# A change to a kernel

A Trainium2 kernel in raw Bass. Each change is traced through the code before it is run; then its result is given, and at the end why.

## The inputs

The reference program's inputs, by name, type and shape:

~~~text
r_x: float32 [1024, 2048]
ids: int32 [1024, 4]
tbl_0: float32 [1000000, 4]
tbl_1: float32 [10000, 4]
tbl_2: float32 [10000, 4]
tbl_3: float32 [100000, 4]
W_top1: float32 [2560, 512]
b_top1: float32 [512]
W_top2: float32 [512, 256]
b_top2: float32 [256]
W_top3: float32 [256, 1]
L0_rec_er_W1: float32 [2048, 2048]
L0_rec_er_b1: float32 [2048]
L0_rec_er_g1: float32 [2048]
L0_rec_er_be1: float32 [2048]
L0_rec_er_W2: float32 [2048, 2048]
L0_rec_er_b2: float32 [2048]
L0_rec_ei_W1: float32 [2048, 2048]
L0_rec_ei_b1: float32 [2048]
L0_rec_ei_g1: float32 [2048]
L0_rec_ei_be1: float32 [2048]
L0_rec_ei_W2: float32 [2048, 2048]
L0_rec_ei_b2: float32 [2048]
L0_rec_Wq_r: float32 [512, 512]
L0_rec_bq_r: float32 [512]
L0_rec_Wq_i: float32 [512, 512]
L0_rec_bq_i: float32 [512]
L0_rec_Wk_r: float32 [512, 512]
L0_rec_bk_r: float32 [512]
L0_rec_Wk_i: float32 [512, 512]
L0_rec_bk_i: float32 [512]
L0_rec_Wv_r: float32 [512, 512]
L0_rec_bv_r: float32 [512]
L0_rec_Wv_i: float32 [512, 512]
L0_rec_bv_i: float32 [512]
L0_rec_Wo_r: float32 [512, 512]
L0_rec_bo_r: float32 [512]
L0_rec_Wo_i: float32 [512, 512]
L0_rec_bo_i: float32 [512]
L0_rec_int_Wr: float32 [4, 512, 512]
L0_rec_int_Wi: float32 [4, 512, 512]
L0_rec_meas_Mr: float32 [512, 512]
L0_rec_meas_Mi: float32 [512, 512]
L0_rec_post_W: float32 [512, 512]
L0_rec_post_b: float32 [512]
L0_rec_post_g: float32 [512]
L0_rec_post_be: float32 [512]
~~~

## The kernel

This version passes the check below. Parts that the changes do not touch are left out, as marked.

~~~python
from contextlib import ExitStack
import concourse.bass as bass
import concourse.mybir as mybir
F32 = mybir.dt.float32
F32R = mybir.dt.float32r
BF16 = mybir.dt.bfloat16
U32 = mybir.dt.uint32
ACT = mybir.ActivationFunctionType
ALU = mybir.AluOpType
AX = mybir.AxisListType
P = 128
TOK = 1024
IN, HID, D, N, OUT = 2048, 2048, 512, 4, 512
# ... lines 14 to 18 left out
W = 512
TT = TOK // P
# ... lines 21 to 24 left out
CHUNKS_A = 2 * HID // W + 1
# ... lines 26 to 30 left out
COL_PG = COL_BC + 8 * KD
COL_PBE = COL_PG + KD
# ... lines 33 to 78 left out
def phase_first_layers(nc, g):
    s = Stage(nc, "a")
    XRAW = 4
    with s.ctx:
# ... lines 83 to 88 left out
        bias = s.sb("bias", [P, CHUNKS_A * W])
# ... lines 90 to 105 left out
        def _(sp):
            sp.dma_start(bias[:, :], g.row1.rearrange("c n -> (c n)").partition_broadcast(P)).then_inc(bias_in, 16)
# ... lines 108 to 138 left out
        def _(dve):
# ... lines 140 to 143 left out
            def evacuate(c):
                for t in range(TT):
# ... lines 146 to 148 left out
                    dve.tensor_tensor(hst[:, t, :], g.ps[:, t, :], bias[:, bass.ts(c, W)],
                                      ALU.add).then_inc(bank_read, 1)
# ... lines 151 to 192 left out
def phase_second_layers(nc, g):
# ... lines 194 to 197 left out
    with s.ctx:
# ... lines 199 to 238 left out
        def _(pool):
# ... lines 240 to 247 left out
            for br in range(2):
# ... lines 249 to 253 left out
                with pool.Fori(0, KD) as k:
                    for pair in range(2):
                        for half in range(2):
                            for h, t, done, sent in ((0, shi, s_hi, st_hi), (1, slo, s_split, st_lo)):
                                pool.wait_ge(done, br * (4 * CH) + k * 8 + (4 * pair + 2 * half + 2 + 4 * h))
                                dst = g.s_scr.rearrange(
                                        "e h c p k n b -> p e h c k (n b)")[
                                    :, br:br + 1, h, half * (W // GB):(half + 1) * (W // GB), bass.ds(k, 1),
                                    2 * pair * GB:2 * pair * GB + 2 * GB]
# ... lines 263 to 269 left out
        def _(act):
# ... lines 271 to 275 left out
            def s_high(br, c):
                for b in range(4):
# ... lines 278 to 281 left out
                    act.activation(shi[:, b // 2, :, b % 2, :], acc[b].rearrange("p (g b) -> p g b", b=GB), ACT.Identity,
                                   bias=b2[:, b % 2:b % 2 + 1]).then_inc(s_hi, 1)
# ... lines 284 to 287 left out
            act.activation(rstd[:, :], mv[:, :, 1], ACT.Sqrt, bias=g.eps_ln[:, :]).then_inc(std_done, 1)
            for br in range(2):
                for j in range(ST):
                    w_high(br * CH, j)
                    for k in (2 * j, 2 * j + 1):
# ... lines 293 to 296 left out
                        act.activation(gf[:, k % 2, :], g.ps[:, 2 * (k % 2):2 * (k % 2) + 2, :].rearrange("p a n -> p (a n)"),
                                       ACT.Gelu, bias=gain_shift(br, 1, k),
                                       scale=gain_shift(br, 0, k)).then_inc(gelu_done, 1)
# ... lines 300 to 314 left out
        def _(dve):
# ... lines 316 to 322 left out
            def s_low(br, c):
                chunk_bias(br * CH + c)
                dve.wait_ge(b2_ready, br * CH + (c + 1))
                for b in range(4):
# ... lines 327 to 329 left out
                    dve.scalar_tensor_tensor(out=slo[:, b // 2, :, b % 2, :],
                                             in0=acc[b].rearrange("p (g b) -> p g b", b=GB),
                                             scalar=b2[:, b % 2:b % 2 + 1],
                                             in1=shi[:, b // 2, :, b % 2, :].bitcast(F32), op0=ALU.add,
# ... lines 334 to 425 left out
def phase_attention(nc, g):
# ... lines 427 to 430 left out
    GH = NG * 2
    NP = 8 * KD
    TR = 6
    M_Q, M_K, M_V, M_O = 0, 2, 4, 6
    with s.ctx:
# ... lines 436 to 447 left out
        mag = s.sb("mag", [P, KD, GH, N])
# ... lines 449 to 468 left out
        summed = s.sem("summed")
        masked = s.sem("masked")
        picked = s.sem("picked")
        mag_done = s.sem("mag_done")
# ... lines 473 to 552 left out
        def _(act):
            def q_evac(b, m):
# ... lines 555 to 557 left out
                for e in range(2):
                    for h in range(2):
                        ins = act.activation(qs[half(e), m % 2, h, :], b_q[half(h), e * C:(e + 1) * C], ACT.Identity,
                                             bias=bcol(M_Q + e, m, half(h)))
                    ins.then_inc(q_read, 1)
            def square(b, m):
                for h in range(2):
                    act.wait_ge(scored, b * 8 + (2 * m + h + 1))
                    if not isinstance(b, int) or 4 * b + m >= 1:
                        act.wait_ge(summed, b * 4 + m)
                    act.activation(sq[:, h, :], b_sc[:, h, :], ACT.Square).then_inc(squared, 1)
# ... lines 569 to 573 left out
            def o_high(b, m):
# ... lines 575 to 577 left out
                for e in range(2):
                    for h in range(2):
                        x = COL_BVH + 2 * m + h
                        ins = act.activation(ohi[half(h), m, e, :], b_pm[half(e), h * C:(h + 1) * C], ACT.Identity,
                                             bias=g.cols[half(e), x:x + 1])
# ... lines 583 to 589 left out
            def magnitude(b):
# ... lines 591 to 593 left out
                act.activation(mag[:, :, :, :], mg2[:, :, :, :], ACT.Sqrt, scale=1.0 / HD,
                               bias=g.tiny_hd[:, :]).then_inc(mag_done, 1)
# ... lines 596 to 600 left out
            def a_high(b, m):
                act.wait_ge(wo_full, b * 4 + (m + 1))
                act.wait_ge(stored[m % 2], b * 128 + 64 * (m // 2 + 1))
                for e in range(2):
                    act.activation(by_state(ahi[:, m % 2, e, :]), by_group(b_vo[:, m % 2, e * C:(e + 1) * C]), ACT.Identity,
                                   bias=bcol(M_O + e, m)).then_inc(a_hi, 1)
# ... lines 607 to 643 left out
        def _(dve):
            def k_evac(b, m):
# ... lines 646 to 648 left out
                for h in range(2):
                    for e, part, at_half, sign in K_PARTS:
                        ins = dve.tensor_scalar(ks[half(at_half), m % 2, h, part, :], b_k[half(h), m % 2, e * C:(e + 1) * C],
                                                bcol(M_K + e, m, half(h)), float(sign), ALU.add, ALU.mult)
                    ins.then_inc(k_read[h], 1)
            def pick(b, m):
# ... lines 655 to 658 left out
                dve.tensor_tensor(m2[:, :].rearrange("p (h c) -> p h c", h=2), sqv[:, 0], sqv[:, 1], ALU.add).then_inc(summed, 1)
                sqv = m2[:, :].rearrange("p (g c) -> p g c", g=GH)
                mask = g.mask[:, :, :].rearrange("p n b -> p (n b)").unsqueeze(1).to_broadcast([P, GH, P])
                dve.wait_ge(summed, b * 4 + (m + 1))
                dve.tensor_tensor(sqv, sqv, mask, ALU.mult).then_inc(masked, 1)
                dve.wait_ge(masked, b * 4 + (m + 1))
                if not isinstance(b, int) or b >= 1:
                    dve.wait_ge(mag_done, b)
                dve.tensor_reduce(mg2[:, m, :, :].rearrange("p g n -> p (g n)"),
                                  m2[:, :].rearrange("p (x b) -> p x b", b=GB), AX.X, ALU.add).then_inc(picked, 1)
            def shift(b):
                dve.wait_ge(mag_done, b + 1)
                if not isinstance(b, int) or b >= 1:
                    dve.wait_ge(dif_done, b)
                dve.tensor_reduce(top[:, :, :].rearrange("p k g -> p (k g)"),
                                  mag[:, :, :, :].rearrange("p k g n -> p (k g) n"), AX.X, ALU.max).then_inc(top_done, 1)
                dve.wait_ge(top_done, b + 1)
                dve.tensor_tensor(dif[:, :, :, :].rearrange("p k g n -> p (k g) n"),
                                  mag[:, :, :, :].rearrange("p k g n -> p (k g) n"),
                                  top[:, :, :].rearrange("p k g -> p (k g)").unsqueeze(2).to_broadcast([P, KD * GH, N]),
                                  ALU.subtract).then_inc(dif_done, 1)
            def total(b):
                dve.wait_ge(exp_done, b + 1)
                dve.tensor_reduce(tot[:, :, :].rearrange("p k g -> p (k g)"),
                                  ex[:, :, :, :].rearrange("p k g n -> p (k g) n"), AX.X, ALU.add).then_inc(tot_done, 1)
# ... lines 684 to 697 left out
            def o_low(b, m):
                dve.wait_ge(o_hi, b * 8 + (2 * m + 2))
                for e in range(2):
                    for h in range(2):
                        ins = dve.scalar_tensor_tensor(
                            out=olo[half(h), m, e, :], in0=b_pm[half(e), h * C:(h + 1) * C],
                            scalar=bcol(M_V + e, m, half(h)), in1=ohi[half(h), m, e, :].bitcast(F32),
                            op0=ALU.add, op1=ALU.subtract)
                    ins.then_inc(o_split, 1)
            def a_low(b, m):
                dve.wait_ge(stored[m % 2], b * 128 + 64 * (m // 2 + 1))
                dve.wait_ge(a_hi, b * 8 + (2 * m + 2))
                for e in range(2):
                    for gr in range(NG):
                        ins = dve.scalar_tensor_tensor(
                            out=by_state(alo[:, m % 2, e, :])[:, gr], in0=by_group(b_vo[:, m % 2, e * C:(e + 1) * C])[:, gr],
                            scalar=bcol(M_O + e, m), in1=by_state(ahi[:, m % 2, e, :].bitcast(F32))[:, gr],
                            op0=ALU.add, op1=ALU.subtract)
# ... lines 716 to 863 left out
def phase_finish(nc, g):
# ... lines 865 to 868 left out
    LEAST = 1e-34
    FLOOR = 2e-38
    HELPED = [(0, 1)]
    WEIGHED = {(0, 1): 0, (0, 2): 1, (0, 3): 1, (1, 2): 2, (1, 3): 2, (2, 3): 2}
    TAKES = sum(WEIGHED[p] for p in HELPED)
    STEPS = 2 + 1 + 6 + 2 * (6 - len(HELPED)) + 3 + sum(WEIGHED.values()) - TAKES
    W_MR, W_MI, W_POST, W_T1, W_T2 = 0, KD, 2 * KD, 3 * KD, 4 * KD
    with s.ctx:
# ... lines 877 to 884 left out
        sqi = s.sb("sqi", [P, 2, W])
        mag = s.sb("mag", [P, N, W])
        inv = s.sb("inv", [P, N, W])
        cs = s.sb("cs", [P, 2, N, W])
        zero = s.sb("zero", [P, N, W], BF16)
# ... lines 890 to 897 left out
        k01 = s.sb("k01", [P, 2])
# ... lines 899 to 912 left out
        z = sqi[:, 0, :]
        yt, yj = sqi[:, 1, 0:TOP2], sqi[:, 1, TOP2:]
# ... lines 915 to 921 left out
        emb_in = s.sem("emb_in")
        k_made = s.sem("k_made")
        a_loaded = [s.sem(f"a_loaded{i}") for i in range(2)]
        negated = s.sem("negated")
        multiplied = s.sem("multiplied")
        squared = s.sem("squared")
        summed = s.sem("summed")
        mag_done = s.sem("mag_done")
        seeded = s.sem("seeded")
# ... lines 931 to 978 left out
        def zeroth(t):
            return isinstance(t, int) and t == 0
        def done_units(t, n):
            return t * N + (N + n + 1)
        def p_of(i, j):
            return pc[:, 0, :] if (i, j) in HELPED else tt[:, 0, :]
        @block.sync
        def _(sp):
            def load(t, n):
                if not zeroth(t) or n >= 2:
                    sp.wait_ge(multiplied, t * 8 + (2 * n - 2))
                for half in range(P // BT):
                    src = g.a_scr[bass.ds(t * (P // BT) + half, 1), n].rearrange("o p v k t -> p (o v k) t")
                    sp.dma_start(ax[:, n % 2, :, :, half * BT:(half + 1) * BT].bitcast(F32).rearrange(
                        "p v k t -> p (v k) t"), src).then_inc(a_loaded[n % 2], 16)
            def piece(i):
                if i >= TR:
                    sp.wait_ge(w_split, i - TR + 1)
                sp.dma_start(wraw[:, i % NP, :], g.w_pieces[PC_INT + i]).then_inc(w_loaded[i % TR], 16)
            def store(t):
                sp.wait_ge(scaled, t + 1)
                sp.dma_start(g.sup_scr[bass.ds(t, 1)].rearrange("o p a n -> p (o a n)"),
                             sup[:, :, :].rearrange("p a n -> p (a n)")).then_inc(stored, 16)
            def sup_back(t):
                sp.wait_ge(stored, 16 * (t + 1))
                if t >= 2:
                    sp.wait_ge(s_turned, 2 * (t - 1))
                sp.dma_start(e_sup[t % 2].rearrange("p a k x -> p (a k x)"),
                             g.sup_scr[t].rearrange("p a n -> p (a n)")).then_inc(sup_in[t % 2], 16)
            def top_x(t):
                if t >= 2:
                    sp.wait_ge(r_turned, t - 1)
                sp.dma_start(tx[t % 2], g.h_scr[CHUNKS_A - 1, t]).then_inc(tx_in[t % 2], 16)
            sp.dma_start(ids[:, :, :], g.ids.rearrange("(t p) f -> p t f", p=P)).then_inc(ids_in, 16)
            load(0, 0)
            for i in range(NP):
                piece(i)
                if i == 2 * KD:
                    load(0, 1)
            load(0, 2)
            load(0, 3)
            for n in range(N):
                load(1, n)
            with sp.Fori(2, LAST) as t:
                for n in range(N):
                    load(t, n)
                store(t - 2)
            for n in range(3):
                load(LAST, n)
            for i in range(NP, NP + 2 * KD):
                piece(i)
            load(LAST, 3)
            store(LAST - 2)
            sp.wait_ge(multiplied, LAST * 8 + 6)
            sup_back(0)
            for i in range(NP + 2 * KD, NP + 4 * KD):
                piece(i)
            top_x(0)
            top_x(1)
            sp.dma_start(row, g.row2.rearrange("o n -> (o n)").partition_broadcast(P)).then_inc(row_in, 16)
            sp.wait_ge(multiplied, LAST * 8 + 8)
            sup_back(1)
            sup_back(2)
            for i in range(NP + 4 * KD, NP + N_TOP):
                piece(i)
            store(LAST - 1)
            sup_back(3)
            sup_back(4)
            sup_back(5)
            top_x(2)
            store(LAST)
            sup_back(6)
            top_x(3)
            sup_back(7)
            for t in range(4, TT):
                top_x(t)
            done = g.out.rearrange("(t p) o -> p (t o)", p=P)
            sp.wait_ge(y_done, LAST)
            sp.dma_start(done[:, 0:LAST], y[:, 0:LAST], allow_slow_non_contiguous=True).then_inc(out_done, 16)
            sp.wait_ge(y_done, TT)
            sp.dma_start(done[:, LAST:TT], y[:, LAST:TT], allow_slow_non_contiguous=True).then_inc(out_done, 16)
            sp.wait_ge(out_done, 32)
        @block.gpsimd
# ... lines 1062 to 1068 stand in the diff
                    pool.tensor_tensor(cs[:, :, 2:4, :], cs[:, :, 0:2, :], cs[:, :, 2:4, :], ALU.add).then_inc(folded, 1)
                else:
                    pool.wait_ge(folded, t * 2 + 1)
                    pool.wait_ge(stored, t * 16)
                    pool.tensor_tensor(sup[:, :, :], cs[:, :, 2, :], cs[:, :, 3, :], ALU.add).then_inc(folded, 1)
            def cosine(t, i, j):
                x = HELPED.index((i, j))
                pool.wait_ge(unit, done_units(t, j))
                if (i, j) == (0, 1):
                    if not zeroth(t):
                        if TAKES:
                            pool.wait_ge(taken, t * TAKES)
                        pool.wait_ge(w_begun, t * N)
                elif (i, j) == (0, 2):
                    pool.wait_ge(w_begun, t * N + 2)
                else:
                    pool.wait_ge(taken, t * TAKES + 1)
                    pool.wait_ge(w_begun, t * N + 3)
                for part in range(2):
                    pool.tensor_tensor(pc[:, part, :], cs[:, part, i, :], cs[:, part, j, :], ALU.mult).then_inc(helped, 1)
                pool.wait_ge(helped, t * (3 * len(HELPED)) + (3 * x + 2))
                pool.tensor_tensor(pc[:, 0, :], pc[:, 0, :], pc[:, 1, :], ALU.add).then_inc(helped, 1)
# ... lines 1091 to 1104 stand in the diff
            pool.wait_ge(ids_in, 16)
            for t in range(TT):
                for f, tbl in enumerate((g.tbl_0, g.tbl_1, g.tbl_2, g.tbl_3)):
                    pool.indirect_dma_start(
                        out=emb[:, t, f * N:(f + 1) * N], out_offset=None, in_=tbl,
                        in_offset=bass.IndirectOffsetOnAxis(ap=ids[:, t, f:f + 1].bitcast(U32), axis=0)).then_inc(emb_in, 16)
            body(0, True)
            body(1, False)
            with pool.Fori(2, TT) as t:
                body(t, False)
            fold(LAST, 0)
            fold(LAST, 1)
        @block.scalar
        def _(act):
            def pieces(i0, i1):
                for i in range(i0, i1):
                    act.wait_ge(w_loaded[i % TR], 16 * (i // TR + 1))
                    act.activation(whi[:, i % NP, :], wraw[:, i % NP, :], ACT.Copy).then_inc(w_hi, 1)
            def negate(t, n):
                act.wait_ge(a_loaded[n % 2], t * 64 + (n // 2) * 32 + 32)
                if not zeroth(t) or n >= 2:
                    act.wait_ge(multiplied, t * 8 + (2 * n - 2))
                for h in range(2):
                    act.activation(ng[:, n % 2, h, :, :], f32(ax[:, n % 2, 2 + h, :, :]), ACT.Copy,
                                   scale=-1.0).then_inc(negated, 1)
            def squares(t, n):
                act.wait_ge(multiplied, t * 8 + (2 * n + 2))
                if not zeroth(t):
# ... lines 1133 to 1153 stand in the diff
                act.wait_ge(st_in, t + 1)
                act.wait_ge(p_made, t * 3 + j)
                act.wait_ge(unit, done_units(t, j))
                for a, b in ((i, j), (j, i)) if j == 1 else ((i, j),):
                    act.activation(inv[:, b, :], p_of(i, j), ACT.Identity, scale=st[:, a * N + b:a * N + b + 1],
                                   bias=st[:, b * N + b:b * N + b + 1]).then_inc(w_begun, 1)
            def length(t):
                act.wait_ge(folded, t * 2 + 2)
                if isinstance(t, int) and t == LAST:
                    junk = cs[:, 0, 0:2, :]
                else:
                    junk = sqi[:, :, :]
                    act.wait_ge(newton, t + 2)
                act.activation(junk, sup[:, :, :], ACT.Square, accum_out=nrm[:, 0:1]).then_inc(len_done, 1)
                act.wait_ge(len_done, t * 2 + 1)
                act.activation(nrm[:, 1:2], nrm[:, 0:1], ACT.Sqrt, bias=g.tiny[:, :]).then_inc(len_done, 1)
            def scale(t):
                act.wait_ge(len_inv, t + 1)
                act.activation(sup[:, :, :], sup[:, :, :], ACT.Copy, scale=nrm[:, 2:3]).then_inc(scaled, 1)
            def body(t, first):
                squares(t, 0)
                magnitude(t, 0)
# ... lines 1176 to 1197 stand in the diff
                    if t >= 2:
                        act.wait_ge(measured, 2 * (t - 1))
                    hi = turned(t, x if sign > 0 else 2)[0]
                    act.activation(hi, g.ps[:, B_SUP + x, :], ACT.Copy, scale=float(sign)).then_inc(s_hi, 1)
            def square_m(t, part):
                act.wait_ge(measured, 2 * t + part + 1)
                if t >= 1:
                    act.wait_ge(m_summed, t)
                act.activation(sqm[:, part, :], g.ps[:, B_M + part, :], ACT.Square).then_inc(m_squared, 1)
            def amplitude(t):
                act.wait_ge(m_summed, t + 1)
                act.activation(amp, amp, ACT.Sqrt).then_inc(amp_done, 1)
            def amp_high(t):
                act.wait_ge(a_turned, t + 1)
                if t >= 1:
                    act.wait_ge(posted, t)
                act.activation(ahi, g.ps[:, B_POST, :], ACT.Copy).then_inc(a_hi, 1)
            def deviation(t):
                act.wait_ge(u_step, t * 3 + 2)
                act.activation(usd[:, 0:1], umv[:, 1:2], ACT.Sqrt, bias=g.eps_ln[:, :]).then_inc(sd_done, 1)
            def gelu(t):
                act.wait_ge(z_turned, t + 1)
                if t >= 1:
                    act.wait_ge(z_split, t)
                else:
                    act.wait_ge(newton, TT)
                for k in range(KD):
                    act.activation(z[:, k * P:(k + 1) * P], g.ps[:, B_TOP1, k * P:(k + 1) * P], ACT.Gelu,
                                   bias=g.cols[:, COL_PBE + k:COL_PBE + k + 1],
                                   scale=g.cols[:, COL_PG + k:COL_PG + k + 1]).then_inc(z_done, 1)
                act.wait_ge(z_done, t * KD + KD)
                if t >= 1:
                    act.wait_ge(top1, t)
                act.activation(zhi, z, ACT.Copy).then_inc(z_hi, 1)
            def relu(t):
                act.wait_ge(r_turned, t + 1)
                if t >= 1:
                    act.wait_ge(top2, t)
                act.activation(rhi, g.ps[:, B_TOP2, :], ACT.Relu).then_inc(r_hi, 1)
            negate(0, 0)
            pieces(0, 3 * KD)
            negate(0, 1)
            pieces(3 * KD, NP)
            act.wait_ge(k_made, 2)
            negate(0, 2)
            body(0, True)
            with act.Fori(1, LAST) as t:
                body(t, False)
            t = LAST
            squares(t, 0)
            magnitude(t, 0)
            negate(t, 3)
            squares(t, 1)
            magnitude(t, 1)
            pieces(NP, NP + KD)
            squares(t, 2)
            magnitude(t, 2)
            pieces(NP + KD, NP + 2 * KD)
            squares(t, 3)
            sup_high(0)
            magnitude(t, 3)
            seed(t)
            strengths(t)
            begin(t, 0, 1)
            length(t - 1)
            square_m(0, 0)
            begin(t, 0, 2)
            scale(t - 1)
            sup_high(1)
            begin(t, 0, 3)
            pieces(NP + 2 * KD, NP + 3 * KD)
            square_m(0, 1)
            amplitude(0)
            for e in range(1, TT + 3):
                if e == 4:
                    length(LAST)
                if e < TT:
                    square_m(e, 0)
                if e + 1 < TT:
                    sup_high(e + 1)
                if e - 1 < TT:
                    amp_high(e - 1)
                if 0 <= e - 2 < TT:
                    gelu(e - 2)
                if 0 <= e - 3 < TT:
                    relu(e - 3)
                if e == 1:
                    pieces(NP + 3 * KD, NP + N_TOP)
                if e == 4:
                    scale(LAST)
                if e < TT:
                    square_m(e, 1)
                    amplitude(e)
                if e - 1 < TT:
                    deviation(e - 1)
        @block.vector
        def _(dve):
            def pieces(i0, i1):
                for i in range(i0, i1):
                    dve.wait_ge(w_hi, i + 1)
                    dve.tensor_tensor(wlo[:, i % NP, :], wraw[:, i % NP, :], f32(whi[:, i % NP, :]),
                                      ALU.subtract).then_inc(w_split, 1)
            def inverse_length(b):
                dve.wait_ge(len_done, b * 2 + 2)
                dve.reciprocal(nrm[:, 2:3], nrm[:, 1:2]).then_inc(len_inv, 1)
            class Tile:
                def __init__(self, t, first):
                    self.t, self.first, self.done, self.takes = t, first, 0, 0
                def link(self, ins):
                    ins.then_inc(chain, 1)
                    self.done += 1
                    dve.wait_ge(chain, self.t * STEPS + self.done)
                def invert(self, n):
                    dve.wait_ge(mag_done, self.t * N + (n + 1))
                    if not self.first and n == 0:
# ... lines 1313 to 1319 stand in the diff
                                             op0=ALU.add, op1=ALU.mult).then_inc(newton, 1)
                    dve.wait_ge(newton, self.t + 1)
                def unit_vector(self, n):
                    if not self.first and n % 2 == 0:
                        dve.wait_ge(folded, self.t * 2 - (1 - n // 2))
                    dve.tensor_tensor(cs[:, :, n, :], g.ps[:, 2 * n:2 * n + 2, :],
                                      inv[:, n, :].unsqueeze(1).to_broadcast([P, 2, W]), ALU.mult).then_inc(unit, 1)
                def pair(self, i, j):
                    t, p = self.t, p_of(i, j)
                    self.link(dve.tensor_tensor(zz[:, :], zero[:, i, :], zero[:, j, :], ALU.add))
                    if (i, j) in HELPED:
                        dve.wait_ge(helped, t * (3 * len(HELPED)) + 3 * (HELPED.index((i, j)) + 1))
                    else:
                        dve.wait_ge(unit, done_units(t, j))
                        if (i, j) != (0, 2):
                            dve.wait_ge(w_begun, t * N + (3 if i == 0 else 4))
                        self.link(dve.tensor_tensor(tt[:, :, :], cs[:, :, i, :], cs[:, :, j, :], ALU.mult))
                        self.link(dve.tensor_tensor(p, p, tt[:, 1, :], ALU.add))
                    ins = dve.tensor_tensor(p, p, zz[:, :], ALU.add)
                    if i == 0:
                        ins.then_inc(p_made, 1)
                        dve.wait_ge(p_made, t * 3 + j)
                    else:
                        self.link(ins)
                def weigh(self, i, j, a, b):
                    dve.wait_ge(st_in, self.t + 1)
                    ins = dve.scalar_tensor_tensor(out=inv[:, b, :], in0=p_of(i, j),
                                                   scalar=st[:, a * N + b:a * N + b + 1],
                                                   in1=inv[:, b, :], op0=ALU.mult, op1=ALU.add)
                    if (i, j) in HELPED:
                        ins.then_inc(taken, 1)
                        self.takes += 1
                        dve.wait_ge(taken, self.t * TAKES + self.takes)
                    else:
                        self.link(ins)
# ... lines 1355 to 1366 stand in the diff
                    self.weigh(0, 2, 2, 0)
                def pairs_03(self):
                    self.pair(0, 3)
                    self.weigh(0, 3, 3, 0)
                    self.rescale(0, 1)
                def pairs_12(self):
                    self.pair(1, 2)
                    dve.wait_ge(w_begun, self.t * N + 3)
                    self.weigh(1, 2, 2, 1)
                    self.weigh(1, 2, 1, 2)
                def pairs_13(self):
                    self.pair(1, 3)
                    self.weigh(1, 3, 3, 1)
                    self.weigh(1, 3, 1, 3)
                    self.rescale(1, 2)
                def pairs_23(self):
                    self.pair(2, 3)
                    self.weigh(2, 3, 3, 2)
                    self.weigh(2, 3, 2, 3)
                    self.rescale(2, 4)
                def product(self):
                    dve.wait_ge(rescaled, self.t * 3 + 3)
                    dve.tensor_tensor(cs[:, :, :, :], cs[:, :, :, :], inv[:, :, :].unsqueeze(1).to_broadcast([P, 2, N, W]),
                                      ALU.mult).then_inc(weighed, 1)
# ... lines 1391 to 1400 stand in the diff
                tile.pairs_03()
                tile.pairs_12()
                tile.pairs_13()
                tile.pairs_23()
                tile.product()
            def sup_low(t):
                for x, sign in ((0, 1), (1, 1), (1, -1)):
                    hi, lo = turned(t, x if sign > 0 else 2)
                    dve.wait_ge(s_hi, t * 3 + (1 if x == 0 else 3))
                    if sign > 0:
                        ins = dve.tensor_tensor(lo, g.ps[:, B_SUP + x, :], f32(hi), ALU.subtract)
                    else:
                        ins = dve.scalar_tensor_tensor(out=lo, in0=g.ps[:, B_SUP + x, :], scalar=-1.0, in1=f32(hi),
                                                       op0=ALU.mult, op1=ALU.subtract)
                    ins.then_inc(s_split, 1)
            def sum_m(t):
                dve.wait_ge(m_squared, t * 2 + 2)
                if t >= 1:
                    dve.wait_ge(a_turned, t)
                dve.tensor_tensor(amp, sqm[:, 0, :], sqm[:, 1, :], ALU.add).then_inc(m_summed, 1)
            def amp_low(t):
                dve.wait_ge(a_hi, t + 1)
                dve.tensor_tensor(alo, g.ps[:, B_POST, :], f32(ahi), ALU.subtract).then_inc(a_split, 1)
            def normalise(t):
                dve.wait_ge(posted, t + 1)
                if t >= 1:
                    dve.wait_ge(z_turned, t)
                dve.tensor_tensor(u, g.ps[:, B_POST, :], row[:, 0:W], ALU.add).then_inc(u_read, 1)
                dve.wait_ge(u_read, t + 1)
                dve.bn_stats(ust[:, :], u).then_inc(u_step, 1)
                dve.wait_ge(u_step, t * 3 + 1)
                dve.bn_aggr(umv[:, :], ust[:, :]).then_inc(u_step, 1)
                dve.wait_ge(sd_done, t + 1)
                dve.reciprocal(usd[:, 1:2], usd[:, 0:1]).then_inc(u_step, 1)
                dve.wait_ge(u_step, t * 3 + 3)
                dve.tensor_scalar(u, u, umv[:, 0:1], usd[:, 1:2], ALU.subtract, ALU.mult).then_inc(u_ready, 1)
            def z_low(t):
                dve.wait_ge(z_hi, t + 1)
                dve.tensor_tensor(zlo, z, f32(zhi), ALU.subtract).then_inc(z_split, 1)
            def add_rx(t):
                dve.wait_ge(tx_in[t % 2], 16 * (t // 2 + 1))
                dve.wait_ge(top1, t + 1)
                dve.tensor_tensor(tx[t % 2], g.ps[:, B_TOP1, :], tx[t % 2], ALU.add).then_inc(t1_read, 1)
            def r_low(t):
                dve.wait_ge(r_hi, t + 1)
                dve.scalar_tensor_tensor(out=rlo, in0=g.ps[:, B_TOP2, :], scalar=0.0, in1=f32(rhi),
                                         op0=ALU.max, op1=ALU.subtract).then_inc(r_split, 1)
            def output(t):
                dve.wait_ge(top2, t + 1)
                dve.tensor_tensor(yt, g.ps[:, B_TOP2, 0:TOP2], row[:, W:W + TOP2], ALU.add).then_inc(y_step, 1)
                dve.wait_ge(y_step, t + 1)
                dve.scalar_tensor_tensor(out=yj, in0=yt, scalar=0.0, in1=row[:, W + TOP2:2 * W],
# ... lines 1453 to 1470 stand in the diff
            tile.pairs_03()
            pieces(NP + 2 * KD, NP + 3 * KD)
            sum_m(0)
            dve.wait_ge(row_in, 16)
            for e in range(1, TT + 3):
                if e == 4:
                    inverse_length(LAST)
                if e + 1 < TT:
                    sup_low(e + 1)
                if e - 1 < TT:
                    amp_low(e - 1)
                if 0 <= e - 2 < TT:
                    z_low(e - 2)
                if 0 <= e - 3 < TT:
                    r_low(e - 3)
                if e == 1:
                    pieces(NP + 3 * KD, NP + N_TOP)
                    tile.pairs_12()
                if e == 2:
                    tile.pairs_23()
                if e < TT:
                    sum_m(e)
                if e - 1 < TT:
                    normalise(e - 1)
                if 0 <= e - 2 < TT:
                    add_rx(e - 2)
                if 0 <= e - 3 < TT:
                    output(e - 3)
                if e == 1:
                    tile.pairs_13()
                if e == 2:
                    tile.product()
        @block.tensor
        def _(pe):
            def vectors(t, n, first):
# ... lines 1506 to 1516 stand in the diff
                                pe.wait_ge(w_split, w + 1)
                            a = ax[:, n % 2, :, k, :]
                            hi, lo = ((a[:, 0], a[:, 1]), (ng[:, n % 2, 0, k, :], ng[:, n % 2, 1, k, :]) if part == 0
                                      else (a[:, 2], a[:, 3]))[x]
                            mm = split3(pe.matmul, g.ps[:, 2 * n + part, :], hi, lo, whi[:, w, :], wlo[:, w, :],
                                        x == 0 and k == 0, x == 1 and k == KD - 1)
                    mm.then_inc(multiplied, 1)
            def turn_sup(t):
                pe.wait_ge(sup_in[t % 2], 16 * (t // 2 + 1))
                if t == 0:
                    pe.wait_ge(unit, done_units(LAST, 0))
                else:
                    pe.wait_ge(s_split, t * 3)
                for part in range(2):
                    for k in range(KD):
                        mm = pe.transpose(g.ps[:, B_SUP + part, k * P:(k + 1) * P], e_sup[t % 2][:, part, k, :], g.ident[:, :])
                    mm.then_inc(s_turned, 1)
            def measure(t, part):
                pe.wait_ge(w_split, NP + W_POST)
                pe.wait_ge(s_split, t * 3 + 3)
                if t == 0:
                    pe.wait_ge(unit, done_units(LAST, 1))
                else:
                    pe.wait_ge(m_squared, 2 * t - 1 + part)
                for i, (x, w) in enumerate(((0, W_MR), (2, W_MI)) if part == 0 else ((0, W_MI), (1, W_MR))):
                    hi, lo = turned(t, x)
                    for k in range(KD):
                        c = slice(k * P, (k + 1) * P)
                        mm = split3(pe.matmul, g.ps[:, B_M + part, :], hi[:, c], lo[:, c], whi[:, w + k, :], wlo[:, w + k, :],
                                    i == 0 and k == 0, i == 1 and k == KD - 1)
                mm.then_inc(measured, 1)
            def turn(src, bank, done):
                for k in range(KD):
                    mm = pe.transpose(g.ps[:, bank, k * P:(k + 1) * P], src[:, k * P:(k + 1) * P], g.ident[:, :])
                mm.then_inc(done, 1)
            def layer(bank, hi, lo, piece, done, width=W):
                for k in range(KD):
                    c = slice(k * P, (k + 1) * P)
                    if width == W:
                        wh, wl = whi[:, piece + k, :], wlo[:, piece + k, :]
                    else:
                        half = slice((k % 2) * width, (k % 2 + 1) * width)
                        wh, wl = whi[:, piece + k // 2, half], wlo[:, piece + k // 2, half]
                    mm = split3(pe.matmul, g.ps[:, bank, 0:width], hi[:, c], lo[:, c], wh, wl, k == 0, k == KD - 1)
                mm.then_inc(done, 1)
            def turn_amp(t):
                pe.wait_ge(amp_done, t + 1)
                if t == 0:
                    pe.wait_ge(unit, done_units(LAST, 2))
                else:
                    pe.wait_ge(u_read, t)
                turn(amp, B_POST, a_turned)
            def post(t):
                pe.wait_ge(w_split, NP + W_T1)
                pe.wait_ge(a_split, t + 1)
                layer(B_POST, ahi, alo, W_POST, posted)
            def turn_z(t):
                pe.wait_ge(u_ready, t + 1)
                if t == 0:
                    pe.wait_ge(unit, done_units(LAST, 2))
                else:
                    pe.wait_ge(t1_read, t)
                turn(u, B_TOP1, z_turned)
            def top_one(t):
                pe.wait_ge(w_split, NP + W_T2)
                pe.wait_ge(z_split, t + 1)
                layer(B_TOP1, zhi, zlo, W_T1, top1)
            def turn_r(t):
                pe.wait_ge(t1_read, t + 1)
                if t == 0:
                    pe.wait_ge(unit, done_units(LAST, 3))
                else:
                    pe.wait_ge(y_step, t)
                turn(tx[t % 2], B_TOP2, r_turned)
            def top_two(t):
                pe.wait_ge(w_split, NP + N_TOP)
                pe.wait_ge(r_split, t + 1)
                layer(B_TOP2, rhi, rlo, W_T2, top2, TOP2)
            pe.sem_inc(unit, N)
            for n in range(N):
# ... lines 1597 to 1620 left out
def build(nc, g):
    with ExitStack() as ctx:
        g.ps = ctx.enter_context(nc.psum_tensor("banks", [P, 8, W], F32))
        g.cols = ctx.enter_context(nc.sbuf_tensor("cols", [P, NCOL], F32))
# ... lines 1625 to 1629 left out
        g.tiny_hd = ctx.enter_context(nc.sbuf_tensor("tiny_hd", [P, 1], F32))
# ... lines 1631 to 1644 left out
    first = [e(b + "_W1").T.reshape(KI, P, 4, W)[:, :, c] for b in ("er", "ei") for c in range(4)]
# ... lines 1646 to 1698 left out
~~~

## The check

Each version is built for the chip and then run in the instruction-level simulator with its race detector on. The run must end, and the outputs must be finite and agree with the reference within bounds. A version can fail by a data race, a semaphore race, a deadlock, NaN or inf, wrong values, a read of memory that it has not written, or a refusal by the build. The simulator fills memory that was never written with NaN and refuses most reads of bytes that still belong to an earlier tile. The race detector takes semaphore waits and drains, with what follows from them, as order. Queue order serves between TensorE's matmuls and transposes, except in the row-tile case below; on another engine it does not order a compute instruction's write after an earlier compute instruction's read, whatever the distance. It also counts as data races, when nothing orders them, two engines on one PSUM bank and 32-partition quadrant, reads included; two matmuls from different row tiles of one tiling mode into one bank and quadrant; and two Pool instructions in which different Q7 cores both read or both write the same 16 partitions, the cores being counted from each operand's start partition. A wait on an engine's compute instruction covers its earlier compute instructions. Most reads of SBUF or PSUM bytes last written under another tensor's name are refused, padding included.

## Change 1, to the kernel above

~~~diff
--- before.py
+++ after.py
@@ -1062,7 +1062,7 @@
         def _(pool):
             def add_squares(t, n):
                 pool.wait_ge(squared, t * 8 + (2 * n + 2))
-                pool.tensor_tensor(mag[:, n, :], mag[:, n, :], sqi[:, n % 2, :], ALU.add).then_inc(summed, 1)
+                pool.tensor_tensor(sqi[:, n % 2, :], mag[:, n, :], sqi[:, n % 2, :], ALU.add).then_inc(summed, 1)
             def fold(t, i):
                 if i == 0:
                     pool.wait_ge(weighed, t + 1)
@@ -1091,14 +1091,12 @@
             def body(t, first):
                 add_squares(t, 0)
                 add_squares(t, 1)
+                add_squares(t, 2)
                 if not first:
                     fold(t - 1, 0)
-                add_squares(t, 2)
-                if not first:
                     fold(t - 1, 1)
-                cosine(t, 0, 1)
                 add_squares(t, 3)
-                for i, j in HELPED[1:]:
+                for i, j in HELPED:
                     cosine(t, i, j)
             pool.memset(k01[:, 0:1], FLOOR).then_inc(k_made, 1)
             pool.memset(k01[:, 1:2], 1.0).then_inc(k_made, 1)
@@ -1133,21 +1131,21 @@
                     act.wait_ge(rescaled, t * 3 - (2 - min(n, 2)))
                 act.activation(mag[:, n, :], g.ps[:, 2 * n, :], ACT.Square).then_inc(squared, 1)
                 if n >= 2:
-                    act.wait_ge(summed, t * N + (n - 1))
+                    act.wait_ge(mag_done, t * N + (n - 1))
                 elif not zeroth(t):
                     act.wait_ge(newton, t)
                 act.activation(sqi[:, n % 2, :], g.ps[:, 2 * n + 1, :], ACT.Square).then_inc(squared, 1)
             def magnitude(t, n):
                 act.wait_ge(summed, t * N + (n + 1))
-                act.activation(zero[:, n, :], mag[:, n, :], ACT.Relu, scale=-1.0 / LEAST, bias=k01[:, 1:2])
-                act.activation(mag[:, n, :], mag[:, n, :], ACT.Sqrt, bias=k01[:, 0:1]).then_inc(mag_done, 1)
+                act.activation(zero[:, n, :], sqi[:, n % 2, :], ACT.Relu, scale=-1.0 / LEAST, bias=k01[:, 1:2])
+                act.activation(mag[:, n, :], sqi[:, n % 2, :], ACT.Sqrt, bias=k01[:, 0:1]).then_inc(mag_done, 1)
             def seed(t):
                 act.wait_ge(mag_done, t * N + N)
-                act.activation(sqi[:, :, :], mag[:, 2:4, :], ACT.Abs_reciprocal_sqrt).then_inc(seeded, 1)
-                act.wait_ge(seeded, t * 2 + 1)
-                act.activation(sqi[:, :, :], sqi[:, :, :], ACT.Square).then_inc(seeded, 1)
+                act.activation(sqi[:, :, :], sqi[:, :, :], ACT.Abs_reciprocal_sqrt, bias=k01[:, 0:1]).then_inc(seeded, 1)
             def strengths(t):
-                if not zeroth(t):
+                if zeroth(t):
+                    act.wait_ge(emb_in, 16 * TT * N)
+                else:
                     act.wait_ge(rescaled, t * 3)
                 act.activation(st[:, :], emb[:, bass.ds(t, 1), :].rearrange("p o x -> p (o x)"), ACT.Copy).then_inc(st_in, 1)
             def begin(t, i, j):
@@ -1176,22 +1174,22 @@
                 negate(t, 3)
                 squares(t, 1)
                 magnitude(t, 1)
+                negate(t + 1, 0)
                 squares(t, 2)
                 magnitude(t, 2)
-                negate(t + 1, 0)
                 squares(t, 3)
                 magnitude(t, 3)
                 seed(t)
                 strengths(t)
+                negate(t + 1, 1)
                 begin(t, 0, 1)
-                negate(t + 1, 1)
                 if not first:
                     length(t - 1)
                 begin(t, 0, 2)
+                negate(t + 1, 2)
                 if not first:
                     scale(t - 1)
                 begin(t, 0, 3)
-                negate(t + 1, 2)
             def sup_high(t):
                 for x, sign in ((0, 1), (1, 1), (1, -1)):
                     act.wait_ge(s_turned, t * 2 + x + 1)
@@ -1313,7 +1311,7 @@
                         dve.wait_ge(weighed, self.t)
                     self.link(dve.reciprocal(inv[:, n, :], mag[:, n, :]))
                 def refine(self):
-                    dve.wait_ge(seeded, self.t * 2 + 2)
+                    dve.wait_ge(seeded, self.t + 1)
                     self.link(dve.scalar_tensor_tensor(out=tt[:, :, :], in0=mag[:, 2:4, :], scalar=-1.0, in1=sqi[:, :, :],
                                                        op0=ALU.mult, op1=ALU.mult))
                     dve.scalar_tensor_tensor(out=inv[:, 2:4, :], in0=tt[:, :, :], scalar=2.0, in1=sqi[:, :, :],
@@ -1355,12 +1353,11 @@
                 def rescale(self, n0, n1):
                     n = slice(n0, n1)
                     dve.tensor_tensor(inv[:, n, :], inv[:, n, :], mag[:, n, :], ALU.mult).then_inc(rescaled, 1)
-                def pairs_0(self):
+                def units(self):
                     self.invert(0)
+                    self.unit_vector(0)
                     self.invert(1)
-                    self.unit_vector(0)
                     self.unit_vector(1)
-                    self.pair(0, 1)
                 def pairs_02(self):
                     self.pair(0, 2)
                     dve.wait_ge(w_begun, self.t * N + 2)
@@ -1391,10 +1388,11 @@
                     assert self.done == STEPS and self.takes == TAKES
             def body(t, first):
                 tile = Tile(t, first)
-                tile.pairs_0()
+                tile.units()
                 tile.refine()
                 tile.unit_vector(2)
                 tile.unit_vector(3)
+                tile.pair(0, 1)
                 tile.pairs_02()
                 if not first:
                     inverse_length(t - 1)
@@ -1453,18 +1451,18 @@
                                          op0=ALU.max, op1=ALU.mult, accum_out=y[:, t:t + 1]).then_inc(y_done, 1)
                 dve.wait_ge(y_done, t + 1)
             pieces(0, NP)
-            dve.wait_ge(emb_in, 16 * TT * N)
             body(0, True)
             body(1, False)
             with dve.Fori(2, LAST) as t:
                 body(t, False)
             tile = Tile(LAST, False)
-            tile.pairs_0()
+            tile.units()
             pieces(NP, NP + 2 * KD)
             sup_low(0)
             tile.refine()
             tile.unit_vector(2)
             tile.unit_vector(3)
+            tile.pair(0, 1)
             tile.pairs_02()
             inverse_length(LAST - 1)
             sup_low(1)
@@ -1506,11 +1504,9 @@
                 pe.wait_ge(a_loaded[n % 2], t * 64 + (n // 2) * 32 + 32)
                 pe.wait_ge(unit, t * N + (n + 1))
                 for part in range(2):
-                    if part == 0 and not first:
-                        pe.wait_ge(negated, t * 8 + (2 * n + 2))
                     for x in range(2):
-                        if part == 0 and first and x == 1:
-                            pe.wait_ge(negated, 2 * n + 2)
+                        if part == 0 and x == 1:
+                            pe.wait_ge(negated, t * 8 + (2 * n + 2))
                         for k in range(KD):
                             w = (2 * n + (x if part == 0 else 1 - x)) * KD + k
                             if part == 0 and first:
~~~

### Trace

1. The hunks, in order.
- Pool `add_squares`: the sum goes to `sqi[:, n % 2, :]`, no longer to `mag`.
- Pool `body`: order add 0, 1, 2, both folds, add 3, `cosine`.
- ACT `squares` waits on `mag_done` in place of `summed`. `magnitude` reads `sqi`. `seed` is one activation, in place on `sqi`, with a bias. `strengths(0)` gains the `emb_in` wait.
- ACT `body`: the three `negate(t + 1, ·)` calls move earlier.
- DVE `refine` waits for `seeded` at `t + 1`.
- `pairs_0` becomes `units`, without `pair(0, 1)`.
- DVE `body` and the LAST tail call `pair(0, 1)` after `unit_vector(3)`. The DVE `emb_in` wait goes.
- PE `vectors`: the `negated` wait sits at `part == 0 and x == 1` for all tiles.

2. Values. Before, the seed was (1/sqrt(mag))² = 1/mag for n = 2, 3. After, at `seed`, slot 0 of `sqi` holds the sum for n = 2 and slot 1 the sum for n = 3. The result is 1/sqrt(sum + FLOOR) = 1/mag, since mag = sqrt(sum + FLOOR). `refine` forms tt = −mag·s and inv = (tt + 2)·s, the same Newton step. `zero` and `mag` come from the same sum as before. `seeded` now rises once per tile, so `t + 1` is right: 1 at t = 0, 8 at t = 7. The bias `k01[:, 0:1]` is written by the Pool memsets, and ACT waits `k_made >= 2` before `body(0)`.

3. Pool's write to `sqi` slot n % 2. It waits `squared >= 8t + 2n + 2`, the ACT write of that slot. Are earlier readers finished?
- n ≥ 2: the readers are `magnitude(t, n − 2)`. `squares` waits `mag_done >= 4t + n − 1`; `magnitude(t, m)` gives 4t + m + 1, so m = n − 2. At t = 3, n = 3 the value is 14, from `magnitude(3, 1)`. The Sqrt increment covers the Relu before it.
- Pool's own earlier access to the slot precedes `summed`, which `magnitude(t, n − 2)` waited on.
- n < 2, t ≥ 1: `newton >= t` is the end of `refine(t − 1)`, which follows `seed(t − 1)`.
- The junk write of `length(t − 2)` lies in ACT `body(t − 1)` and is followed by ACT's own wait on `len_done`.
Each access is ordered by a wait.

4. `mag[:, n]`. ACT Square writes it, Pool reads it, and ACT Sqrt overwrites it after `summed >= 4t + n + 1`, the increment of that Pool read. `seed` waits `mag_done >= 4t + 4`, after the last reads of both slots. Both Pool inputs and the output start at partition 0, as before.

5. `length(t − 1)` writes junk into `sqi` after `newton >= t + 1`, which follows `refine(t)`. `gelu` and `output` use `sqi` under unchanged waits.

6. Deadlock, ACT moves. `negate(t+1, 0)` waits `multiplied >= 8(t+1) − 2 = 8t + 6`, which is `vectors(t, 2)`. That needs `negate(t, 2)` from the previous body, or from before `body(0)`, and `unit` of tile t − 1. The load (t+1, 0) waits on the same value.
On SP, `store(t − 2)` follows the loads of tile t and waits on `scale(t − 2)` in ACT `body(t − 1)`. That `scale` comes after `negate(t, 2)`, whose load (t, 2) precedes the store. Load (t, 3) waits for `multiplied >= 8t + 4`, `vectors(t, 1)`, which needs only `negate(t, 1)` and `unit(t − 1, 1)`.
`negate(t+1, 1)` needs 8t + 8, `vectors(t, 3)`, already met by `squares(t, 3)`.
`negate(t+1, 2)` needs 8t + 10, `vectors(t+1, 0)`. That needs `unit >= 4t + 5`, `unit_vector(t, 0)`, and `negate(t+1, 0)`. Both are earlier and independent of later ACT work.

7. Deadlock, Pool and DVE. `fold(t − 1, 0)` waits on `weighed >= t`, the DVE product of t − 1. `fold(t − 1, 1)` waits `stored >= 16(t − 1)`, `store(t − 2)`, reachable by step 6.
`unit_vector(t, 0)` waits `folded >= 2t − 1`, which now comes after `add_squares(t, 2)`. That add needs `squares(t, 2)`: `rescaled >= 3t`, `vectors(t, 2)` and `magnitude(t, 0)`. None of them needs `unit(t, ·)`; `negate(t+1, 0)` ahead of it needs only `vectors(t, 2)`.
`add_squares(t, 3)` follows the folds and needs only `squares(t, 3)`. `cosine(t)` follows it and waits `unit(t, 1)`. DVE runs `refine`, which needs `seed`, then `pair(0, 1)`, which needs `helped`. ACT `begin(t, 0, 1)` follows `seed` and waits on `p_made`. No cycle forms. At t = 0 the folds are absent. `STEPS` is unchanged, since links only move.

8. The LAST tile. DVE runs `units`, then `pieces(NP, NP + 2KD)`, which needs ACT pieces before `squares(7, 3)`. `sup_low(0)` needs `sup_high(0)` and `turn_sup(0)`, which waits on `unit(7, 0)`. On ACT, `sup_high(0)` comes after `squares(7, 3)`. `unit(7, 0)` needs `fold(6, 0)` after `add_squares(7, 2)`; `squares(7, 2)` comes after ACT `pieces(NP, NP + KD)`, whose SP loads follow load (7, 2) and wait on `w_split` values at most NP + KD − 6. With KD = 4 these come from the first DVE pieces. The second four wait up to NP + 2, which DVE reaches after `units`, and `units` does not need them. Load (7, 3) follows them, and `negate(7, 3)` stands first in the ACT tail, waiting on that load. So ACT blocks at `negate(7, 3)` until SP passes `piece(NP + 7)`.

9. That dependency, in numbers. `piece(i)` waits `w_split >= i − TR + 1`. TR of this phase is left out; the 6 printed belongs to the attention phase, so the figure in step 8 is an assumption. In the passing version DVE `pieces(NP, ·)` also needs ACT `pieces(NP, ·)`, which come after `negate(7, 3)`. SP must therefore pass `piece(NP + 7)` with `w_split <= NP`, which forces TR ≥ 8. This corrects step 8: the `w_split` waits of all eight loads depend only on the first DVE pieces, and the change adds no edge to them.

10. `pair(0, 1)` moved after `refine`. It writes `zz` and `pc[:, 0]`, and reads `zero[:, 0:2]` after the `mag_done` waits in `invert`. `zz` of the previous tile is closed by later links. `tt` in `pair(0, 2)` follows the `newton` wait.
`begin(t, 0, 1)` overwrites `inv[:, 0:2]` after `unit >= done_units(t, 1)`. `begin(t, 0, 2)` overwrites `inv[:, 2]` after `unit(t, 2)`. `cosine` rewrites `pc` after `w_begun >= 4t`, with TAKES = 0.

11. PSUM banks. `squares(t, n)` on ACT and `unit_vector(n)` on DVE read banks 2n, 2n + 1. For n < 2 `invert(n)` waits on `mag_done`; for n ≥ 2 the order runs through `seeded`. `unit_vector(0)` reads `inv[:, 0]` after the link in `invert(0)`. `invert(1)` writes `inv[:, 1]` after `weighed >= t`, waited in `invert(0)`.

12. `emb` is read by `strengths` on ACT, which now waits for 512 = 8·4·16, the full count. PE: x = 0 of part 0 reads only `a`; `ng` is read at x = 1, after `negated >= 8t + 2n + 2`. For t = 0 this equals the old value. `negated` keeps its order, (t,3), (t+1,0), (t+1,1), (t+1,2).

13. Weighing. No race, cycle or wrong count was found. The riskiest new access is the ACT rewrite of a `sqi` slot that `magnitude` read, closed by `act.wait_ge(mag_done, t * N + (n - 1))`. A residual risk is seed accuracy or the bias on `Abs_reciprocal_sqrt`, of which the Trainium skill does not say. The forecast is a pass.

Verdict before the run: it passes the check (chance of passing: 80 in 100).

### Result

The version passed the check. It also gave the right result on a Trainium2 chip.

## Why change 1 passed

A near version failed with a data race:

~~~text
RaceCondition: Single-core race (core 0)
READ(i_emb) without proper synchronization with prior op WRITE(i_emb) that updates i_emb_in to 16, but this READ only waited on i_emb_in >= 0. The prior op is SDMA packets on SWDGE queue 0 (qPoolDynamic) engines 0,1,2,3,4,5,6,7,8,9,10,11,12,13,14,15 (#168 on engine 0).
Prior Instruction I-7453 :  PL DMACopy out=[dt.float32@i_emb_set:[[128, 128], [1, 4]]] in=[dt.float32@tbl_0_set:[[4, 1000000], [1, 4]], dt.uint32@i_ids_set:[[32, 128], [1, 1]], R[Pool_last_index_7451]] queue=qPoolDynamic mode=Copy oob_is_err=True cce_op=AluOpType.bypass single_packet=False ant_dge_precooked=False  update:S[i_emb_in]+=16
[cut]
~~~

From that version to this one:

~~~diff
--- before.py
+++ after.py
@@ -1144,5 +1144,7 @@
                 act.activation(sqi[:, :, :], sqi[:, :, :], ACT.Abs_reciprocal_sqrt, bias=k01[:, 0:1]).then_inc(seeded, 1)
             def strengths(t):
-                if not zeroth(t):
+                if zeroth(t):
+                    act.wait_ge(emb_in, 16 * TT * N)
+                else:
                     act.wait_ge(rescaled, t * 3)
                 act.activation(st[:, :], emb[:, bass.ds(t, 1), :].rearrange("p o x -> p (o x)"), ACT.Copy).then_inc(st_in, 1)
@@ -1450,5 +1452,4 @@
                 dve.wait_ge(y_done, t + 1)
             pieces(0, NP)
-            dve.wait_ge(emb_in, 16 * TT * N)
             body(0, True)
             body(1, False)
~~~

The version holds because the reader of `emb` now waits for the gathers itself. Pool fills `emb` with TT·N = 32 indirect DMAs, each adding 16 to `emb_in`; ACT reads it in `strengths`.

Before the change the wait stood on DVE, ahead of `body(0, True)`. It reached ACT through Pool: `cosine(0, 0, 1)` waits on `unit`, which DVE raises after its `emb_in` wait, and it stood ahead of `add_squares(t, 3)`, whose `summed` the ACT `magnitude(0, 3)` awaits before `strengths(0)`. The change puts `cosine` after `add_squares(t, 3)`, which breaks that chain.

The near version kept the DVE wait and had none in `strengths(0)`. Its message names READ(i_emb) against the Pool DMACopy from `tbl_0`, having waited only on `i_emb_in >= 0`. The reader is cut from the message; the only read of `emb` in the printed code is the ACT Copy in `strengths`, and at t = 0 no ACT wait ahead of it followed the gathers.

The line `act.wait_ge(emb_in, 16 * TT * N)` closes this: 16·8·4 = 512, the full count. Later tiles follow on the same engine. DVE reads only `st`, after `st_in`, so its wait can go.

The rule comes from the message and the check: accesses on different engines are ordered by waits and drains, and a wait on one engine does not cover another without a chain. The Trainium skill, "DMA: Bandwidth & Descriptors", states that only a DMA's full increment means the data has landed. The chip run gave the right result.

The trace in hindsight. Step 12 decided it: `strengths` waits for 512 on `emb_in`. Step 13 ranked the `sqi` rewrite riskiest; the failing run concerned `emb`.

Step 6 is false in "Load (t, 3) waits for `multiplied >= 8t + 4`, `vectors(t, 1)`, which needs only `negate(t, 1)` and `unit(t − 1, 1)`": it also needs `a_loaded` and `vectors(t, 0)` ahead on PE. No cycle follows.

Step 7's "needs only `vectors(t, 2)`" for `negate(t+1, 0)` likewise leaves out the load (t+1, 0), which follows `store(t − 2)` on SP; again no cycle follows.

Step 8 is right that the first four loads wait for at most NP + KD − 6, which is NP − 2 with the guessed TR = 6 and is lower with TR ≥ 8. It is false in "The second four wait up to NP + 2, which DVE reaches after `units`": DVE needs ACT's pieces for that, and they stand after `negate(7, 3)`, so TR = 6 would deadlock; step 9 replaced it with TR ≥ 8. It is also false in "`negate(7, 3)` stands first in the ACT tail": `squares(t, 0)` and `magnitude(t, 0)` come before it.

Steps 8 and 9 rested on left-out TR and KD. The pass settles the seed accuracy and bias doubt.

To carry over. When stages are reordered across engines, check that each first read of a DMA-filled buffer has the DMA's full semaphore count on the reading engine, or a printed chain of waits from the engine that holds it.
